# Normalised multi-head attention followed by a gated expert feed-forward layer

A Trainium2 kernel in Tile, and a series of changes to it. Each change is traced through the code, then its result is given.

The kernel normalises two batches of 512 tokens, projects them to 32 query, key and value heads with a seven-product scheme over matrix blocks, and keeps the results in DRAM tiles such as `keptq`, `keptk` and `keptv`. A loop over 64 head and batch pairs then forms scores, subtracts the column maximum, takes exponentials, weights the values and adds the output projection into `ys`, while the remaining value products run between its steps. A residual step and a gated expert layer finish each batch. TensorE multiplies into eight PSUM banks, VectorE and ScalarE empty them, GpSimd forms weight sums and cross-partition maxima, and `nc.sync` issues the DMAs. `IN_ORDER` keeps four engines in the order of the code, and the semaphores derived from tile accesses, together with the slots of each pool, order the rest.

## The inputs

The reference program's inputs, by name, type and shape:

~~~text
L0_attn_hidden_states: float32 [2, 512, 512]
L0_attn_Wq: float32 [512, 4096]
L0_attn_bq: float32 [4096]
L0_attn_Wk: float32 [512, 4096]
L0_attn_bk: float32 [4096]
L0_attn_Wv: float32 [512, 4096]
L0_attn_bv: float32 [4096]
L0_attn_Wo: float32 [4096, 512]
L0_attn_bo: float32 [512]
L0_attn_gq: float32 [4096]
L0_attn_gk: float32 [4096]
L0_ffn_W_base: float32 [512, 512]
L0_ffn_b_base: float32 [512]
L0_ffn_W_gate: float32 [8, 512]
L0_ffn_W_thr: float32 [1, 512]
L0_ffn_b_thr: float32 [1]
L0_ffn_A: float32 [8, 16, 512]
L0_ffn_B: float32 [8, 512, 16]
~~~

## The kernel

This version passes the check below.

~~~python
from contextlib import ExitStack
import concourse.bass as bass
import concourse.tile as tile
from concourse import mybir
from concourse.bass import ts
from concourse.bass_isa import ReduceOp
from concourse.masks import make_identity
from concourse._compat import with_exitstack
F32 = mybir.dt.float32
AF = mybir.ActivationFunctionType
ALU = mybir.AluOpType
AX = mybir.AxisListType
P = 128
S = 512
D = 512
H = 32
INNER = H * P
NT = S // P
NK = D // P
GH = 4
E, R = 8, 16
ET = mybir.EngineType
IN_ORDER = {ET.PE, ET.DVE, ET.Activation, ET.Pool}
LN_EPS = 1e-5
RMS_EPS = 1e-6
@with_exitstack
def kernel_body(ctx: ExitStack, tc: tile.TileContext, x, wq, wk, wv, wo, vecs, rows, wbase, gates, bexp, out):
    nc = tc.nc
    B = x.shape[0]
    N = H * B
    const = ctx.enter_context(tc.tile_pool(name="const", bufs=1))
    xpool = ctx.enter_context(tc.tile_pool(name="xpool", bufs=B * NT))
    npool = ctx.enter_context(tc.tile_pool(name="npool", bufs=B * NK))
    ypool = ctx.enter_context(tc.tile_pool(name="ypool", bufs=B * NT))
    upool = ctx.enter_context(tc.tile_pool(name="upool", bufs=7))
    vpool = ctx.enter_context(tc.tile_pool(name="vpool", bufs=3 * NT))
    qpool = ctx.enter_context(tc.tile_pool(name="qpool", bufs=5))
    kpool = ctx.enter_context(tc.tile_pool(name="kpool", bufs=5))
    opool = ctx.enter_context(tc.tile_pool(name="opool", bufs=GH * B + 5))
    spool = ctx.enter_context(tc.tile_pool(name="spool", bufs=3))
    tmp = ctx.enter_context(tc.tile_pool(name="tmp", bufs=4))
    wpool = ctx.enter_context(tc.tile_pool(name="wpool", bufs=2))
    hpool = ctx.enter_context(tc.tile_pool(name="hpool", bufs=3))
    small = ctx.enter_context(tc.tile_pool(name="small", bufs=4))
    psum = ctx.enter_context(tc.tile_pool(name="psum", bufs=4, space=bass.MemoryType.PSUM))
    dram = ctx.enter_context(tc.tile_pool(name="dram", bufs=1, space=bass.MemoryType.DRAM))
    def tt(name):
        return tmp.tile([P, 512], F32, tag="tmp", name=name)
    def wide(name):
        return spool.tile([P, NT, 512], F32, tag="wide", name=name)
    turn_of = [0]
    def pt(name, tag=None):
        if tag is None:
            tag = ("ps", "aux")[turn_of[0] % 2]
            turn_of[0] += 1
        return psum.tile([P, 512], F32, tag=tag, name=name)
    def load_x(b, t, name):
        xt = xpool.tile([P, D], F32, tag="x", name=f"{name}{b}_{t}")
        nc.sync.dma_start(out=xt, in_=x[b, ts(t, P), :])
        return xt
    def load_w(src, name):
        w = wpool.tile([P, 4, 512], F32, tag="w", name=name)
        nc.sync.dma_start(out=w, in_=src.rearrange("(c p) f -> p c f", p=P))
        return w
    xs = [[load_x(b, t, "x") for t in range(NT)] for b in range(B)]
    wq0 = load_w(wq[:, ts(0, GH * P)], "w_q0")
    ident = const.tile([P, P], F32, tag="ident", name="ident")
    make_identity(nc, ident)
    ones = const.tile([P, P], F32, tag="ones", name="ones")
    nc.gpsimd.memset(ones, 1.0)
    epst = const.tile([P, 3], F32, tag="epst", name="epst")
    nc.gpsimd.memset(epst[:, 0:1], LN_EPS)
    nc.gpsimd.memset(epst[:, 1:2], RMS_EPS)
    nc.gpsimd.memset(epst[:, 2:3], P * RMS_EPS)
    vec = const.tile([P, 5, H], F32, tag="vec", name="vec")
    nc.sync.dma_start(out=vec, in_=vecs)
    bq, bk, bv = (vec[:, i, :] for i in range(3))
    row = const.tile([P, 2 * D + 1], F32, tag="row", name="row")
    nc.sync.dma_start(out=row, in_=rows.partition_broadcast(P))
    bo_b, bbase_b, bthr = row[:, 0:D], row[:, D : 2 * D], row[:, 2 * D : 2 * D + 1]
    nbthr = const.tile([P, 1], F32, tag="nbthr", name="nbthr")
    def norms(srcs, name):
        waiting = []
        def ready():
            i, mv, rs = waiting.pop(0)
            nc.vector.reciprocal(rs, rs)
            shift = small.tile([P, 1], F32, tag="shift", name=f"shift_{name}_{i}")
            nc.vector.scalar_tensor_tensor(shift, mv[:, 0:1], -1.0, rs, ALU.mult, ALU.mult)
            return i, rs, shift
        for i, src in enumerate(srcs):
            st = small.tile([P, 6], F32, tag="st", name=f"st_{name}_{i}")
            mv = small.tile([P, 2], F32, tag="mv", name=f"mv_{name}_{i}")
            nc.vector.bn_stats(st, src)
            nc.vector.bn_aggr(mv, st)
            rs = small.tile([P, 1], F32, tag="rs", name=f"rs_{name}_{i}")
            nc.scalar.activation(rs, mv[:, 1:2], AF.Sqrt, bias=epst[:, 0:1], scale=1.0)
            waiting.append((i, mv, rs))
            if i > 0:
                yield ready()
        yield ready()
    def norm_transposed(tiles, name, tag):
        n = wide(f"n_{name}")
        pss = [pt(f"nt_{name}_{c}", tag) for c in range(NK)]
        for i, rs, shift in norms(tiles, name):
            nc.scalar.activation(n[:, i, :], tiles[i], AF.Identity, bias=shift, scale=rs)
            for c in range(NK):
                nc.tensor.transpose(pss[c][:, ts(i, P)], n[:, i, ts(c, P)], ident)
        outs = []
        for c in range(NK):
            o = npool.tile([P, 512], F32, tag="nT", name=f"nT_{name}_{c}")
            if c % 2 == 0:
                nc.vector.tensor_copy(o, pss[c])
            else:
                nc.scalar.copy(o, pss[c])
            outs.append(o)
        return outs
    def token_sums(xTs):
        (b11, b21), (b12, b22) = ((xT[0:2], xT[2:4]) for xT in xTs)
        t1, t2, t3, t4 = (
            [xpool.tile([P, 512], F32, tag="x", name=f"t{i + 1}_{c}") for c in range(2)] for i in range(4)
        )
        for c in range(2):
            nc.vector.tensor_tensor(t1[c], b12[c], b11[c], ALU.subtract)
            nc.vector.tensor_tensor(t2[c], b22[c], t1[c], ALU.subtract)
            nc.vector.tensor_tensor(t3[c], b22[c], b12[c], ALU.subtract)
            nc.vector.tensor_tensor(t4[c], b21[c], t2[c], ALU.subtract)
        return [t1, t2, t3, t4]
    def weight_sums(w, name):
        a11, a12, a21, a22 = w[:, 0:2, 0:256], w[:, 2:4, 0:256], w[:, 0:2, 256:512], w[:, 2:4, 256:512]
        out = [vpool.tile([P, 2, 256], F32, tag="v", name=f"s{i + 1}_{name}") for i in range(4)]
        s1, s2, s3, s4 = out
        nc.gpsimd.tensor_tensor(s1, a21, a22, ALU.add)
        nc.gpsimd.tensor_tensor(s2, s1, a11, ALU.subtract)
        nc.gpsimd.tensor_tensor(s3, a11, a21, ALU.subtract)
        nc.gpsimd.tensor_tensor(s4, a12, s2, ALU.subtract)
        return [a11, a12, a22] + out
    def project(xTs, sums, w_src, bias, step, name, pools, keep, accs, parts, between=lambda: None):
        G = H // GH
        begun = set()
        for g in range(G):
            a11, a12, a22, s1, s2, s3, s4 = parts
            if g + 1 < G:
                w = load_w(w_src[:, ts(g + 1, GH * P)], f"w_{name}{g + 1}")
                parts = weight_sums(w, f"{name}{g + 1}")
            def product(i, a, x, j):
                ps = pt(f"p{i}_{name}{g}_{j}")
                for c in range(2):
                    nc.tensor.matmul(ps, a[:, c, ts(j, P)], x[c], start=(c == 0), stop=(c == 1))
                return ps
            def column(v, j):
                return v[:, g * GH + j : g * GH + j + 1]
            def tile_of(what, j):
                return opool.tile([P, 512], F32, tag="o", name=f"{what}_{name}{g}_{j}")
            def head(b, j):
                pool, tag = pools[j // 2 if len(pools) > 1 else 0]
                return pool.tile([P, 512], F32, tag=tag, name=f"{name}{b}_{g * GH + j}")
            def keep_it(o, b, j):
                h = g * GH + j
                if b not in begun:
                    begun.add(b)
                    nc.scalar.activation(accs[b], o, AF.Square)
                else:
                    sq = tt(f"sq_{name}{b}_{h}")
                    nc.scalar.activation(sq, o, AF.Square)
                    nc.gpsimd.tensor_tensor(accs[b], accs[b], sq, ALU.add)
                nc.sync.dma_start(out=keep[b, h], in_=o)
            two = range(2)
            u1 = [tile_of("u1", j) for j in two]
            for j in two:
                ps = product(1, a11, xTs[0][0:2], j)
                nc.scalar.activation(u1[j], ps, AF.Identity, bias=column(bias, j), scale=1.0)
            for j in two:
                ps = product(2, a12, xTs[0][2:4], j)
                o = head(0, j)
                nc.vector.tensor_tensor(o, ps, u1[j], ALU.add)
                keep_it(o, 0, j)
            if len(xTs) < B:
                xTs.append(norm_transposed(xs[1], "a1", "aux"))
                sums.extend(token_sums(xTs))
            t1, t2, t3, t4 = sums
            between()
            u2 = [tile_of("u2", j) for j in two]
            for j in two:
                ps = product(6, s2, t2, j)
                nc.vector.tensor_tensor(u2[j], ps, u1[j], ALU.add)
            between()
            u3 = [tile_of("u3", j) for j in two]
            for j in two:
                ps = product(7, s3, t3, j)
                nc.vector.scalar_tensor_tensor(u3[j], ps, column(step, j), u2[j], ALU.add, ALU.add)
            between()
            for j in two:
                ps = product(4, a22, t4, j)
                o = head(0, j + 2)
                nc.vector.tensor_tensor(o, ps, u3[j], ALU.add)
                keep_it(o, 0, j + 2)
            between()
            for j in two:
                ps = product(5, s1, t1, j)
                o = head(1, j + 2)
                nc.vector.tensor_tensor(o, ps, u3[j], ALU.add)
                nc.vector.tensor_tensor(u2[j], ps, u2[j], ALU.add)
                keep_it(o, 1, j + 2)
            between()
            for j in two:
                ps = product(3, s4, xTs[1][2:4], j)
                o = head(1, j)
                nc.vector.tensor_tensor(o, ps, u2[j], ALU.add)
                keep_it(o, 1, j)
            yield g
    def attention():
        xTs = [norm_transposed(xs[0], "a0", "aux")]
        nc.vector.tensor_scalar(nbthr, bthr, -1.0, None, ALU.mult)
        gqk = const.tile([P, H], F32, tag="gqk", name="gqk")
        nc.vector.tensor_tensor(gqk, vec[:, 3, :], vec[:, 4, :], ALU.mult)
        same = const.tile([P, 4, 32], F32, tag="same", name="same")
        for i in range(4):
            rows32 = slice(32 * i, 32 * i + 32)
            for j in range(4):
                nc.vector.tensor_copy(same[rows32, j, :], ident[rows32, rows32])
        rqs = [ypool.tile([P, 512], F32, tag="y", name=f"rq{b}") for b in range(B)]
        rks = [const.tile([P, NT], F32, tag=f"rk{b}", name=f"rk{b}") for b in range(B)]
        keptq = dram.tile([B, H, P, 512], F32, tag="q", name="keptq")
        keptk = dram.tile([B, H, P, 512], F32, tag="k", name="keptk")
        G = GH * B
        NG = H // GH
        accq = [ypool.tile([P, 512], F32, tag="y", name=f"accq{b}") for b in range(B)]
        acck = [ypool.tile([P, 512], F32, tag="y", name=f"acck{b}") for b in range(B)]
        steps = const.tile([P, 2, H], F32, tag="steps", name="steps")
        for i in range(2):
            of, to = (v.rearrange("p (g j) -> p g j", j=GH) for v in (vec[:, i, :], steps[:, i, :]))
            nc.vector.tensor_tensor(to[:, :, 0:2], of[:, :, 2:4], of[:, :, 0:2], ALU.subtract)
        keptw = dram.tile([NG // 2, 4, 2, P, 512], F32, tag="w", name="keptw")
        wvq = wv.rearrange("(k c p) (q f) -> k c p q f", p=P, c=2, f=512)
        def value_sums(p, c):
            a11, a12, a21, a22 = ws = [kpool.tile([P, 512], F32, tag="k", name=f"a{i}_v{p}_{c}") for i in range(4)]
            for w, (q, k) in zip(ws, ((0, 0), (0, 1), (1, 0), (1, 1))):
                nc.sync.dma_start(out=w, in_=wvq[k, c, :, 2 * p + q, :])
            s1, s3, s4 = a22, a21, a12
            s2 = kpool.tile([P, 512], F32, tag="k", name=f"s2_v{p}_{c}")
            nc.gpsimd.tensor_tensor(s1, a21, a22, ALU.add)
            nc.gpsimd.tensor_tensor(s2, s1, a11, ALU.subtract)
            nc.gpsimd.tensor_tensor(s3, a11, a21, ALU.subtract)
            nc.gpsimd.tensor_tensor(s4, a12, s2, ALU.subtract)
            for i, w in enumerate((s1, s2, s3, s4)):
                nc.sync.dma_start(out=keptw[p, i, c], in_=w)
        keptqs = dram.tile([B, H, P, 512], F32, tag="qs", name="keptqs")
        scale_steps = []
        def scale_some():
            for _ in range(2):
                if scale_steps:
                    scale_steps.pop(0)()
        def scalings():
            fours = {}
            def four_of(n):
                g, b = divmod(n, B)
                q4 = fours[n] = wide(f"q4_{b}_{g}")
                nc.sync.dma_start(out=q4, in_=keptq[b, ts(g, GH)].rearrange("h p f -> p h f"))
            def scaled(n, j):
                g, b = divmod(n, B)
                q, h = fours[n][:, j, :], g * GH + j
                nc.vector.scalar_tensor_tensor(q, q, gqk[:, h : h + 1], rqs[b], ALU.mult, ALU.mult)
                nc.sync.dma_start(out=keptqs[b, h], in_=q)
                if j == GH - 1 and n + 3 < NG * B:
                    four_of(n + 3)
            for n in range(3):
                four_of(n)
            return [lambda n=n, j=j: scaled(n, j) for n in range(NG * B) for j in range(GH)]
        sums4 = []
        for g in project(xTs, sums4, wq, bq, steps[:, 0, :], "q", [(qpool, "q")], keptq, accq, weight_sums(wq0, "q0")):
            if g == NG - 2:
                k_parts = weight_sums(load_w(wk[:, ts(0, GH * P)], "w_k0"), "k0")
            value_sums(g // 2, g % 2)
        for g in project(xTs, sums4, wk, bk, steps[:, 1, :], "k", [(kpool, "k"), (upool, "u")], keptk, acck, k_parts, between=scale_some):
            if g == 0:
                for b in range(B):
                    ssq = pt(f"ssq{b}")
                    nc.tensor.matmul(ssq, ones, accq[b], start=True, stop=True)
                    nc.scalar.activation(rqs[b], ssq, AF.Sqrt, bias=epst[:, 1:2], scale=1.0 / INNER)
                    nc.vector.reciprocal(rqs[b], rqs[b])
                scale_steps.extend(scalings())
        def key_scales(b):
            ssk = pt(f"ssk{b}")
            for t in range(NT):
                nc.tensor.matmul(ssk[:, t : t + 1], acck[b][:, ts(t, P)], ones[:, 0:1], start=True, stop=True)
            nc.scalar.activation(rks[b], ssk[:, 0:NT], AF.Sqrt, bias=epst[:, 2:3], scale=float(P) / INNER)
            nc.vector.reciprocal(rks[b], rks[b])
        vs, wos = {}, {}
        def load_wo(g):
            wos[g] = load_w(wo[ts(g, GH * P), :], f"wo{g}")
        keptv = dram.tile([B, H // GH, NT, P, 512], F32, tag="v", name="keptv")
        def values():
            t1, t2, t3, t4 = sums4
            (b11, b21), (_, b22) = ((xT[0:2], xT[2:4]) for xT in xTs)
            def weights(p, i):
                w = hpool.tile([P, 2, 512], F32, tag="h", name=f"w{i}_v{p}")
                if i in (1, 2, 4):
                    q, k = ((0, 0), (0, 1), None, (1, 1))[i - 1]
                    nc.sync.dma_start(out=w, in_=wvq[k, :, :, 2 * p + q, :].rearrange("c p f -> p c f"))
                else:
                    nc.sync.dma_start(out=w, in_=keptw[p, {5: 0, 6: 1, 7: 2, 3: 3}[i]].rearrange("c p f -> p c f"))
                return w
            order = ((1, b11), (2, b21), (6, t2), (7, t3), (4, t4), (5, t1), (3, b22))
            todo = [(p, tiles, i, x) for p in range(NG // 2) for tiles in ((0, 1), (2, 3)) for i, x in order]
            ws = [weights(p, i) for p, _, i, _ in todo[0:2]]
            u1, u2, u3 = {}, {}, {}
            for n, (p, tiles, i, x) in enumerate(todo):
                w = ws.pop(0)
                if n + 2 < len(todo):
                    ws.append(weights(todo[n + 2][0], todo[n + 2][2]))
                for t in tiles:
                    ps = pt(f"v{i}_{p}_{t}", "aux")
                    for c in range(2):
                        nc.tensor.matmul(ps, x[c][:, ts(t, P)], w[:, c, :], start=(c == 0), stop=(c == 1))
                    def tile_of(what):
                        return upool.tile([P, 512], F32, tag="u", name=f"{what}_v{p}_{t}")
                    def exits(i=i, p=p, t=t, ps=ps, tile_of=tile_of):
                        def keep(b, half, u):
                            o = tile_of(f"o{b}{half}")
                            nc.vector.tensor_tensor(o, ps, u, ALU.add)
                            nc.sync.dma_start(out=keptv[b, 2 * p + half, t], in_=o)
                        if i == 1:
                            u1[t] = tile_of("u1")
                            nc.scalar.copy(u1[t], ps)
                        elif i == 2:
                            keep(0, 0, u1[t])
                        elif i == 6:
                            u2[t] = u1[t]
                            nc.vector.tensor_tensor(u2[t], ps, u1[t], ALU.add)
                        elif i == 7:
                            u3[t] = tile_of("u3")
                            nc.vector.tensor_tensor(u3[t], ps, u2[t], ALU.add)
                        elif i == 4:
                            keep(0, 1, u3[t])
                        elif i == 5:
                            keep(1, 1, u3[t])
                            nc.vector.tensor_tensor(u2[t], ps, u2[t], ALU.add)
                        else:
                            keep(1, 0, u2[t])
                    yield exits
        def fetch_v(b, g):
            for t in range(NT):
                v = vpool.tile([P, 512], F32, tag="v", name=f"v{b}_{g}_{t}")
                nc.sync.dma_start(out=v, in_=keptv[b, g, t])
                vs[b, g, t] = v
        qs, kk = {}, {}
        def fetch(i):
            h, b = divmod(i, B)
            k = kpool.tile([P, 512], F32, tag="k", name=f"kh{b}_{h}")
            nc.sync.dma_start(out=k, in_=keptk[b, h])
            q = qpool.tile([P, 512], F32, tag="q", name=f"qh{b}_{h}")
            nc.sync.dma_start(out=q, in_=keptqs[b, h])
            qs[i], kk[i] = q, k
        ss, ms = {}, {}
        def scores(i):
            h, b = divmod(i, B)
            s = wide(f"s{b}_{h}")
            for k in range(NT):
                ps = pt(f"pss{b}_{h}_{k}", "ps")
                nc.tensor.matmul(ps, kk[i][:, ts(k, P)], qs[i], start=True, stop=True)
                nc.scalar.activation(s[:, k, :], ps, AF.Copy, scale=rks[b][:, k : k + 1])
            ss[i] = s
        def top_of(i):
            if i == N:
                return
            s = ss[i]
            m = spool.tile([P, 2, 512], F32, tag="m", name=f"m{i}", bufs=1)
            nc.vector.tensor_tensor(m, s[:, 0:2, :], s[:, 2:4, :], ALU.max)
            nc.vector.tensor_tensor(m[:, 0, :], m[:, 0, :], m[:, 1, :], ALU.max)
            ms[i] = tt(f"top{i}")
            nc.gpsimd.partition_all_reduce(ms[i], m[:, 0, :], P, ReduceOp.max)
        def sums(i):
            quarters = small.tile([P, NT, 16], F32, tag="quarters", name=f"quarters{i}")
            nc.vector.tensor_reduce(
                quarters.rearrange("p k j -> p (k j)"),
                ss[i].rearrange("p k (j r) -> p (k j) r", r=32),
                AX.X,
                ALU.add,
                apply_transpose=True,
            )
            part = small.tile([P, 16], F32, tag="part", name=f"part{i}")
            nc.vector.tensor_reduce(part, quarters.rearrange("p k j -> p j k"), AX.X, ALU.add)
            return part
        def reciprocals(i, part):
            psd = pt(f"psd{i}", "ps")
            nc.tensor.matmul(psd[:, 0:16], same.rearrange("p i c -> p (i c)"), part, start=True, stop=True)
            inv = small.tile([P, 16], F32, tag="inv", name=f"inv{i}")
            nc.vector.reciprocal(inv, psd[:, 0:16])
            r = tt(f"r{i}")
            nc.vector.transpose(
                r.rearrange("p (j c) -> p j c", c=32), inv.unsqueeze(2).to_broadcast([P, 16, 32])
            )
            return r
        def below_top(i):
            s, top = ss[i], ms[i]
            nc.vector.tensor_tensor(s, s, top.unsqueeze(1).to_broadcast([P, NT, 512]), ALU.subtract)
        def exponentials(i):
            nc.scalar.activation(ss[i], ss[i], AF.Exp)
        os = {}
        def weighted(i):
            h, b = divmod(i, B)
            g, j = divmod(h, GH)
            po = pt(f"o{b}_{h}", "aux")
            for k in range(NT):
                nc.tensor.matmul(po, vs[b, g, k][:, ts(j, P)], ss[i][:, k, :], start=(k == 0), stop=(k == NT - 1))
            return po
        def divided(i, po, r):
            h, b = divmod(i, B)
            o = opool.tile([P, 512], F32, tag="o", name=f"oh{b}_{h}")
            nc.vector.tensor_tensor(o, po, r, ALU.mult)
            nc.scalar.activation(o, o, AF.Identity, bias=bv[:, h : h + 1], scale=1.0)
            os[b, h] = o
        ys = [ypool.tile([P, 512], F32, tag="y", name=f"y{n}") for n in range(B * NT)]
        def outward(g, n, tag=None):
            b, t = divmod(n, NT)
            ps = pt(f"psy{b}_{g}_{t}", tag or "aux")
            for j in range(GH):
                o = os[b, g * GH + j]
                nc.tensor.matmul(ps, o[:, ts(t, P)], wos[g][:, j, :], start=(j == 0), stop=(j == GH - 1))
            return lambda: nc.vector.tensor_tensor(ys[n], ps, bo_b if g == 0 else ys[n], ALU.add)
        v_steps = values()
        for n in range(28):
            next(v_steps)()
            if n in (2, 4):
                key_scales(n // 2 - 1)
            if n == 12:
                for i in range(3):
                    fetch(i)
            if n == 18:
                scores(0)
                top_of(0)
        for b in range(B):
            fetch_v(b, 0)
        left = 28 * (NG // 2 - 1)
        po = None
        for i in range(N):
            g, n = divmod(i, G)
            if i + 3 < N:
                fetch(i + 3)
            if n == 2:
                load_wo(g)
            if n >= G - 2 and g + 1 < NG:
                fetch_v(n - G + 2, g + 1)
            part = sums(i - 1) if i > 0 else None
            below_top(i)
            if i + 1 < N:
                scores(i + 1)
            exponentials(i)
            if i > 0:
                divided(i - 1, po, reciprocals(i - 1, part))
            exits = []
            want = 28 * (i + 1) // G if i < G else 28 + 56 * (i + 1 - G) // (5 * G - 4)
            while left and 84 - left < want:
                exits.append(next(v_steps))
                left -= 1
            adds = [outward(g - 1, n)] if g > 0 else []
            top_of(i + 1)
            for work in exits + adds:
                work()
            po = weighted(i)
        divided(N - 1, po, reciprocals(N - 1, sums(N - 1)))
        again = [[kpool.tile([P, 512], F32, tag="k", name=f"xr{b}_{t}") for t in range(NT)] for b in range(B)]
        for b in range(B):
            for t in range(NT):
                nc.sync.dma_start(out=again[b][t], in_=x[b, ts(t, P), :])
        wb = load_w(wbase, "wb")
        bexp_sb = hpool.tile([P, 2, 512], F32, tag="h", name="bexp_sb")[:, 0, :]
        gate_sb = hpool.tile([P, 1024], F32, tag="h", name="gate_sb")[:, 0 : NK * (E * R + E + 1)].rearrange(
            "p (c f) -> p c f", c=NK
        )
        nc.sync.dma_start(out=gate_sb, in_=gates.rearrange("(c p) f -> p c f", p=P))
        nc.sync.dma_start(out=bexp_sb, in_=bexp)
        adds = [outward(NG - 1, n, "ps") for n in range(NT)]
        for add in adds:
            add()
        adds = [outward(NG - 1, NT + n, "aux") for n in range(NT)]
        for b in range(B):
            x2 = ys[b * NT : (b + 1) * NT]
            for _ in residual(again[b], x2, f"r{b}"):
                pass
            if b == 0:
                first = ffn(0, x2, wb, gate_sb, bexp_sb)
                next(first)
                for add in adds:
                    add()
                next(first)
            else:
                second = ffn(1, x2, wb, gate_sb, bexp_sb)
                for part in (second, first, first, second, second):
                    next(part)
                for _ in first:
                    pass
                for _ in second:
                    pass
    def residual(xts, ys, name):
        waiting = []
        def add():
            i, rs = waiting.pop(0)
            nc.vector.scalar_tensor_tensor(ys[i], ys[i], rs, xts[i], ALU.mult, ALU.add)
            return i
        for i, rs, shift in norms(ys, name):
            nc.scalar.activation(xts[i], xts[i], AF.Identity, bias=shift, scale=1.0)
            if waiting:
                yield add()
            waiting.append((i, rs))
        yield add()
    def ffn(b, xs, w, gate_sb, bexp_sb):
        xT = norm_transposed(xs, f"f{b}", "ps" if b == 0 else "aux")
        yield
        hs = wide(f"hs{b}")[:, :, 0 : E * R + E + 1]
        for t in range(NT):
            ps = pt(f"hg{b}_{t}", "aux")
            for c in range(NK):
                nc.tensor.matmul(
                    ps[:, 0 : E * R + E + 1], xT[c][:, ts(t, P)], gate_sb[:, c, :], start=(c == 0), stop=(c == NK - 1)
                )
            nc.scalar.copy(hs[:, t, :], ps[:, 0 : E * R + E + 1])
        pss = []
        for t in range(NT):
            ps = pt(f"f{b}_{t}", "ps")
            for c in range(NK):
                nc.tensor.matmul(ps, xT[c][:, ts(t, P)], w[:, c, :], start=(c == 0), stop=False)
            pss.append(ps)
        yield
        def sm(name, n=NT):
            return small.tile([P, n], F32, tag=name, name=f"{name}{b}", bufs=1)
        def per_token(v):
            return v.unsqueeze(2).to_broadcast([P, NT, E])
        gl = hs[:, :, E * R : E * R + E]
        mx = sm("gmx")
        nc.vector.tensor_reduce(mx, gl, AX.X, ALU.max)
        ew = small.tile([P, NT, E], F32, tag="ew", name=f"ew{b}", bufs=1)
        nc.vector.tensor_tensor(ew, gl, per_token(mx), ALU.subtract)
        nc.scalar.activation(ew, ew, AF.Exp)
        thr = sm("thr")
        nc.scalar.activation(thr, hs[:, :, E * R + E], AF.Exp, bias=nbthr, scale=-1.0)
        nc.vector.tensor_scalar(thr, thr, 8.0, 8.0, ALU.mult, ALU.add)
        nc.vector.reciprocal(thr, thr)
        se = sm("gse")
        nc.vector.tensor_reduce(se, ew, AX.X, ALU.add)
        nc.vector.reciprocal(se, se)
        nc.vector.tensor_tensor(ew, ew, per_token(se), ALU.mult)
        nc.vector.tensor_tensor(ew, ew, per_token(thr), ALU.subtract)
        nc.vector.tensor_scalar(ew, ew, 0.0, None, ALU.max)
        ws = sm("gws")
        nc.vector.tensor_reduce(ws, ew, AX.X, ALU.add)
        iz = sm("giz")
        nc.vector.tensor_scalar(iz, ws, 0.0, None, ALU.is_equal)
        nc.vector.tensor_tensor(ws, ws, iz, ALU.add)
        nc.vector.reciprocal(ws, ws)
        nc.vector.tensor_scalar(ws, ws, 2.0, None, ALU.mult)
        nc.vector.tensor_tensor(ew, ew, per_token(ws), ALU.mult)
        pst = pt(f"hT{b}", "aux")
        for t in range(NT):
            hw = tt(f"hw{b}_{t}")
            nc.vector.tensor_tensor(
                hw[:, 0 : E * R].rearrange("p (e r) -> p e r", r=R),
                hs[:, t, 0 : E * R].rearrange("p (e r) -> p e r", r=R),
                ew[:, t, :].unsqueeze(2).to_broadcast([P, E, R]),
                ALU.mult,
            )
            nc.tensor.transpose(pst[:, ts(t, P)], hw[:, 0:P], ident)
        yield
        hT = tt(f"hwT{b}")
        nc.scalar.copy(hT, pst)
        zs = []
        for t in range(NT):
            nc.tensor.matmul(pss[t], hT[:, ts(t, P)], bexp_sb, start=False, stop=True)
            z = vpool.tile([P, 512], F32, tag="v", name=f"z{b}_{t}")
            nc.vector.tensor_tensor(z, pss[t], bbase_b, ALU.add)
            zs.append(z)
        yield
        for t in residual(xs, zs, f"z{b}"):
            nc.sync.dma_start(out=out[b, ts(t, P), :], in_=zs[t])
    with tc.manual_schedule(engines=IN_ORDER):
        attention()
def kernel(
    L0_attn_hidden_states, L0_attn_Wq, L0_attn_bq, L0_attn_Wk, L0_attn_bk, L0_attn_Wv, L0_attn_bv, L0_attn_Wo,
    L0_attn_bo, L0_attn_gq, L0_attn_gk, L0_ffn_W_base, L0_ffn_b_base, L0_ffn_W_gate, L0_ffn_W_thr, L0_ffn_b_thr,
    L0_ffn_A, L0_ffn_B,
):
    import numpy as np
    import concourse.bacc as bacc
    from concourse.bass_utils import run_bass_kernel_spmd
    head_vectors = [L0_attn_bq, L0_attn_bk, L0_attn_bv, L0_attn_gq, L0_attn_gk]
    arrays = {
        "x": L0_attn_hidden_states,
        "wq": L0_attn_Wq,
        "wk": L0_attn_Wk,
        "wv": L0_attn_Wv,
        "wo": L0_attn_Wo,
        "vecs": np.stack([np.asarray(v).reshape(H, P).T for v in head_vectors], axis=1),
        "rows": np.concatenate([np.asarray(v).reshape(-1) for v in (L0_attn_bo, L0_ffn_b_base, L0_ffn_b_thr)]),
        "wbase": np.asarray(L0_ffn_W_base).T,
        "gates": np.concatenate(
            [np.asarray(L0_ffn_A).reshape(E * R, D), np.asarray(L0_ffn_W_gate), np.asarray(L0_ffn_W_thr)], axis=0
        ).T,
        "bexp": np.asarray(L0_ffn_B).transpose(0, 2, 1).reshape(E * R, D),
    }
    arrays = {f"in_{k}": np.ascontiguousarray(v) for k, v in arrays.items()}
    shape = arrays["in_x"].shape
    nc = bacc.Bacc("TRN2", target_bir_lowering=False, num_devices=1)
    args = [nc.dram_tensor(k, v.shape, mybir.dt.from_np(v.dtype), kind="ExternalInput").ap() for k, v in arrays.items()]
    args.append(nc.dram_tensor("out", shape, F32, kind="ExternalOutput").ap())
    with tile.TileContext(nc) as tc:
        kernel_body(tc, *args)
    r = run_bass_kernel_spmd(nc, [arrays], core_ids=[0])
    return r.results[0]["out"]
~~~

## The check

Each version is built for the chip and then run in the instruction-level simulator with its race detector on. The run must end, and the outputs must be finite and agree with the reference within bounds. A version can fail by a data race (a PSUM bank conflict among them), a semaphore race, a deadlock, NaN or inf, wrong values, a read of memory that it has not written, or a refusal by the build. The simulator fills memory that was never written with NaN and refuses most reads of bytes that still belong to an earlier tile. Tile gives a tile its slot at its first write; tiles of one tag take their slots in the order in which the code first writes them, while other ready work may be reordered; a deadlock over slots is found when the kernel is built.

## Change 1, to the kernel above

~~~diff
--- before.py
+++ after.py
@@ -134,9 +134,10 @@
         nc.gpsimd.tensor_tensor(s3, a11, a21, ALU.subtract)
         nc.gpsimd.tensor_tensor(s4, a12, s2, ALU.subtract)
         return [a11, a12, a22] + out
-    def project(xTs, sums, w_src, bias, step, name, pools, keep, accs, parts, between=lambda: None):
+    def project(xTs, sums, w_src, bias, step, name, pool, keep, accs, w, between=lambda: None):
         G = H // GH
         begun = set()
+        parts = weight_sums(w, f"{name}0")
         for g in range(G):
             a11, a12, a22, s1, s2, s3, s4 = parts
             if g + 1 < G:
@@ -152,8 +153,7 @@
             def tile_of(what, j):
                 return opool.tile([P, 512], F32, tag="o", name=f"{what}_{name}{g}_{j}")
             def head(b, j):
-                pool, tag = pools[j // 2 if len(pools) > 1 else 0]
-                return pool.tile([P, 512], F32, tag=tag, name=f"{name}{b}_{g * GH + j}")
+                return pool.tile([P, 512], F32, tag=name, name=f"{name}{b}_{g * GH + j}")
             def keep_it(o, b, j):
                 h = g * GH + j
                 if b not in begun:
@@ -245,40 +245,29 @@
             for i, w in enumerate((s1, s2, s3, s4)):
                 nc.sync.dma_start(out=keptw[p, i, c], in_=w)
         keptqs = dram.tile([B, H, P, 512], F32, tag="qs", name="keptqs")
-        scale_steps = []
+        def scaled(i):
+            h, b = divmod(i, B)
+            q = qpool.tile([P, 512], F32, tag="q", name=f"qr{b}_{h}")
+            nc.sync.dma_start(out=q, in_=keptq[b, h])
+            nc.vector.scalar_tensor_tensor(q, q, gqk[:, h : h + 1], rqs[b], ALU.mult, ALU.mult)
+            nc.sync.dma_start(out=keptqs[b, h], in_=q)
+        pending = []
         def scale_some():
             for _ in range(2):
-                if scale_steps:
-                    scale_steps.pop(0)()
-        def scalings():
-            fours = {}
-            def four_of(n):
-                g, b = divmod(n, B)
-                q4 = fours[n] = wide(f"q4_{b}_{g}")
-                nc.sync.dma_start(out=q4, in_=keptq[b, ts(g, GH)].rearrange("h p f -> p h f"))
-            def scaled(n, j):
-                g, b = divmod(n, B)
-                q, h = fours[n][:, j, :], g * GH + j
-                nc.vector.scalar_tensor_tensor(q, q, gqk[:, h : h + 1], rqs[b], ALU.mult, ALU.mult)
-                nc.sync.dma_start(out=keptqs[b, h], in_=q)
-                if j == GH - 1 and n + 3 < NG * B:
-                    four_of(n + 3)
-            for n in range(3):
-                four_of(n)
-            return [lambda n=n, j=j: scaled(n, j) for n in range(NG * B) for j in range(GH)]
+                if pending:
+                    scaled(pending.pop(0))
         sums4 = []
-        for g in project(xTs, sums4, wq, bq, steps[:, 0, :], "q", [(qpool, "q")], keptq, accq, weight_sums(wq0, "q0")):
-            if g == NG - 2:
-                k_parts = weight_sums(load_w(wk[:, ts(0, GH * P)], "w_k0"), "k0")
+        for g in project(xTs, sums4, wq, bq, steps[:, 0, :], "q", qpool, keptq, accq, wq0):
             value_sums(g // 2, g % 2)
-        for g in project(xTs, sums4, wk, bk, steps[:, 1, :], "k", [(kpool, "k"), (upool, "u")], keptk, acck, k_parts, between=scale_some):
+        wk0 = load_w(wk[:, ts(0, GH * P)], "w_k0")
+        for g in project(xTs, sums4, wk, bk, steps[:, 1, :], "k", kpool, keptk, acck, wk0, between=scale_some):
             if g == 0:
                 for b in range(B):
                     ssq = pt(f"ssq{b}")
                     nc.tensor.matmul(ssq, ones, accq[b], start=True, stop=True)
                     nc.scalar.activation(rqs[b], ssq, AF.Sqrt, bias=epst[:, 1:2], scale=1.0 / INNER)
                     nc.vector.reciprocal(rqs[b], rqs[b])
-                scale_steps.extend(scalings())
+                pending.extend(range(N))
         def key_scales(b):
             ssk = pt(f"ssk{b}")
             for t in range(NT):
@@ -364,22 +353,24 @@
             if i == N:
                 return
             s = ss[i]
-            m = spool.tile([P, 2, 512], F32, tag="m", name=f"m{i}", bufs=1)
-            nc.vector.tensor_tensor(m, s[:, 0:2, :], s[:, 2:4, :], ALU.max)
-            nc.vector.tensor_tensor(m[:, 0, :], m[:, 0, :], m[:, 1, :], ALU.max)
+            m = tt(f"m{i}")
+            nc.vector.tensor_tensor(m, s[:, 0, :], s[:, 1, :], ALU.max)
+            nc.vector.tensor_tensor(m, m, s[:, 2, :], ALU.max)
+            nc.vector.tensor_tensor(m, m, s[:, 3, :], ALU.max)
             ms[i] = tt(f"top{i}")
-            nc.gpsimd.partition_all_reduce(ms[i], m[:, 0, :], P, ReduceOp.max)
+            nc.gpsimd.partition_all_reduce(ms[i], m, P, ReduceOp.max)
         def sums(i):
-            quarters = small.tile([P, NT, 16], F32, tag="quarters", name=f"quarters{i}")
-            nc.vector.tensor_reduce(
-                quarters.rearrange("p k j -> p (k j)"),
-                ss[i].rearrange("p k (j r) -> p (k j) r", r=32),
-                AX.X,
-                ALU.add,
-                apply_transpose=True,
-            )
+            s = ss[i]
+            d = tt(f"d{i}")
+            nc.vector.tensor_tensor(d, s[:, 0, :], s[:, 1, :], ALU.add)
+            nc.vector.tensor_tensor(d, d, s[:, 2, :], ALU.add)
+            nc.vector.tensor_tensor(d, d, s[:, 3, :], ALU.add)
+            return d
+        def turned(i, d):
+            dT = tt(f"dT{i}")
+            nc.vector.transpose(dT, d)
             part = small.tile([P, 16], F32, tag="part", name=f"part{i}")
-            nc.vector.tensor_reduce(part, quarters.rearrange("p k j -> p j k"), AX.X, ALU.add)
+            nc.vector.tensor_reduce(part, dT.rearrange("p (j r) -> p j r", r=32), AX.X, ALU.add)
             return part
         def reciprocals(i, part):
             psd = pt(f"psd{i}", "ps")
@@ -441,7 +432,7 @@
                 load_wo(g)
             if n >= G - 2 and g + 1 < NG:
                 fetch_v(n - G + 2, g + 1)
-            part = sums(i - 1) if i > 0 else None
+            part = turned(i - 1, sums(i - 1)) if i > 0 else None
             below_top(i)
             if i + 1 < N:
                 scores(i + 1)
@@ -458,7 +449,7 @@
             for work in exits + adds:
                 work()
             po = weighted(i)
-        divided(N - 1, po, reciprocals(N - 1, sums(N - 1)))
+        divided(N - 1, po, reciprocals(N - 1, turned(N - 1, sums(N - 1))))
         again = [[kpool.tile([P, 512], F32, tag="k", name=f"xr{b}_{t}") for t in range(NT)] for b in range(B)]
         for b in range(B):
             for t in range(NT):
~~~

This change scales each q head through its own `qpool` tile, feeds all key heads from `kpool`, calls `weight_sums` inside `project`, and forms the column maxima and sums in `tmp` tiles `m`, `d` and `dT`. Two things are to be checked: whether four `tmp` slots serve `m`, `top`, `d`, `dT` and `r` in write order, and whether `scale_some` empties `pending` before `fetch` reads `keptqs`.

`m0`, `top0`, `m1` and `top1` fill the four slots by the end of trip 0. Each later trip writes `d`, `dT`, `r`, `m` and `top` in that order, the last trip without `m` and `top`, each in a slot freed by an earlier tile. In trip 1 `d` and `dT` follow `m0` and `top0`, whose readers stand before that trip. From trip 2 on, the tile four writes back is for `d` the previous `dT`, read last by the `tensor_reduce` into `part`; for `dT` the previous `r`, read by `divided`; for `r` the previous `m`, read by `partition_all_reduce`; for `m` the previous `top`, read by `below_top(i)`; for `top` this trip's `d`, read by `nc.vector.transpose`. All five readers stand earlier in the code than the waiting write, so no circle forms.

`project` calls `between()` five times a group, and `scale_some` runs `scaled` at most twice per call. `pending.extend(range(N))` adds 64 entries after group 0, when `rqs` is ready. Groups 1 to 7 offer 70 runs, and the last four entries go in group 7. `fetch` first runs at `n == 12` of the later `v_steps` loop, so every `keptqs` store precedes its load.

Verdict: it passes the check.

Result: the version passed the check.

## Change 2, on top of change 1

~~~diff
--- before.py
+++ after.py
@@ -38,7 +38,7 @@
     kpool = ctx.enter_context(tc.tile_pool(name="kpool", bufs=5))
     opool = ctx.enter_context(tc.tile_pool(name="opool", bufs=GH * B + 5))
     spool = ctx.enter_context(tc.tile_pool(name="spool", bufs=3))
-    tmp = ctx.enter_context(tc.tile_pool(name="tmp", bufs=4))
+    tmp = ctx.enter_context(tc.tile_pool(name="tmp", bufs=6))
     wpool = ctx.enter_context(tc.tile_pool(name="wpool", bufs=2))
     hpool = ctx.enter_context(tc.tile_pool(name="hpool", bufs=3))
     small = ctx.enter_context(tc.tile_pool(name="small", bufs=4))
~~~

This change raises the `tmp` pool from four buffers to six, so that tiles of tag `tmp` share six slots. Two things are to be checked: whether all the pools together, with six `tmp` slots, fit in the SBUF bytes usable in each partition, and whether each `tmp` slot passes to a later tile only after the last reader of the earlier one, such as `below_top` for `top`.

With tiles rounded up to 32 bytes, `const` takes 6,816 bytes, or 6.65625 KiB. `xpool`, `npool` and `ypool` take 16 KiB each, `upool` 14, `vpool` 24, `qpool` and `kpool` 10 each, `opool` 26, the three `wide` tiles of `spool` 24, `tmp` now 12, `wpool` 16 and `hpool` 12. `small` adds 1.28125 KiB, which makes 203.9375. The Trainium skill's page "SBUF — State Buffer" gives about 208 KiB usable per partition, so everything fits.

Trips 1 to 62 of the head loop write `d`, `dT`, `r`, `m` and `top`; trip 0 writes only `m` and `top`, and trip 63 only `d`, `dT` and `r`. With six slots a write finds one free once the tile six places back and all before it are released. In trip 1 `d` and `dT` follow two `sq` tiles that `project` has finished with, and `r`, `m` and `top` follow `m0`, `top0` and `m1`. From trip 2 on the tile six places back is for `d` the `top` that `below_top` read in the trip before, for `dT` the previous `d`, for `r` the previous `dT`, for `m` the previous `r`, and for `top` the previous `m`. Their readers, which are `below_top`, `transpose`, `tensor_reduce`, `divided` and `partition_all_reduce`, all stand earlier in the code. A slot is released only after every access to its tile, so no write overtakes a reader or waits on later work.

Verdict: it passes the check.

Result: the version passed the check.

## Change 3, on top of change 1

~~~diff
--- before.py
+++ after.py
@@ -134,10 +134,9 @@
         nc.gpsimd.tensor_tensor(s3, a11, a21, ALU.subtract)
         nc.gpsimd.tensor_tensor(s4, a12, s2, ALU.subtract)
         return [a11, a12, a22] + out
-    def project(xTs, sums, w_src, bias, step, name, pool, keep, accs, w, between=lambda: None):
+    def project(xTs, sums, w_src, bias, step, name, pool, keep, accs, parts, between=lambda: None):
         G = H // GH
         begun = set()
-        parts = weight_sums(w, f"{name}0")
         for g in range(G):
             a11, a12, a22, s1, s2, s3, s4 = parts
             if g + 1 < G:
@@ -257,10 +256,11 @@
                 if pending:
                     scaled(pending.pop(0))
         sums4 = []
-        for g in project(xTs, sums4, wq, bq, steps[:, 0, :], "q", qpool, keptq, accq, wq0):
+        for g in project(xTs, sums4, wq, bq, steps[:, 0, :], "q", qpool, keptq, accq, weight_sums(wq0, "q0")):
+            if g == NG - 2:
+                k_parts = weight_sums(load_w(wk[:, ts(0, GH * P)], "w_k0"), "k0")
             value_sums(g // 2, g % 2)
-        wk0 = load_w(wk[:, ts(0, GH * P)], "w_k0")
-        for g in project(xTs, sums4, wk, bk, steps[:, 1, :], "k", kpool, keptk, acck, wk0, between=scale_some):
+        for g in project(xTs, sums4, wk, bk, steps[:, 1, :], "k", kpool, keptk, acck, k_parts, between=scale_some):
             if g == 0:
                 for b in range(B):
                     ssq = pt(f"ssq{b}")
~~~

This change passes ready-made `parts` to `project` and issues the load of `w_k0` and its `weight_sums` inside the query loop, at `g == NG - 2`. Two things are to be checked: whether the two `wpool` slots let `w_k0` be written while the last query group still needs its own weights, and whether the twelve `vpool` slots hold every set of sums alive at that point.

`w_q0` to `w_q7` are eight loads, and `w_k0` is the ninth through two `wpool` slots. Group 6 loads `w_q7` before its own products, so when the loop body runs at `g == NG - 2`, which is 6, the slots hold `w_q6` and `w_q7`. `w_k0` takes the slot of `w_q6`, whose readers are its `weight_sums` call and products 1, 2 and 4 of group 6, all placed before `yield g`. The load waits for them, and `w_q7` stays in place for group 7.

Each `weight_sums` call writes four `vpool` tiles, so twelve slots hold three sets. The `k0` set is the ninth and takes the slots of the `q5` set, which products 3, 5, 6 and 7 of group 5 read last. The `q6` and `q7` sets keep the other eight slots. The `k0` sums on GpSimd wait only for work that stands before them, so group 7 is not blocked in a circle. `k_parts` is bound before the key `project` receives it.

Verdict: it passes the check.

Result: the version passed the check.

## Change 4, on top of change 2

~~~diff
--- before.py
+++ after.py
@@ -36,7 +36,7 @@
     vpool = ctx.enter_context(tc.tile_pool(name="vpool", bufs=3 * NT))
     qpool = ctx.enter_context(tc.tile_pool(name="qpool", bufs=5))
     kpool = ctx.enter_context(tc.tile_pool(name="kpool", bufs=5))
-    opool = ctx.enter_context(tc.tile_pool(name="opool", bufs=GH * B + 5))
+    opool = ctx.enter_context(tc.tile_pool(name="opool", bufs=GH * B + 8))
     spool = ctx.enter_context(tc.tile_pool(name="spool", bufs=3))
     tmp = ctx.enter_context(tc.tile_pool(name="tmp", bufs=6))
     wpool = ctx.enter_context(tc.tile_pool(name="wpool", bufs=2))
@@ -420,8 +420,8 @@
             if n == 18:
                 scores(0)
                 top_of(0)
-        for b in range(B):
-            fetch_v(b, 0)
+                for b in range(B):
+                    fetch_v(b, 0)
         left = 28 * (NG // 2 - 1)
         po = None
         for i in range(N):
@@ -440,7 +440,7 @@
             if i > 0:
                 divided(i - 1, po, reciprocals(i - 1, part))
             exits = []
-            want = 28 * (i + 1) // G if i < G else 28 + 56 * (i + 1 - G) // (5 * G - 4)
+            want = 28 * (i + 1) // G if i < G else 28 + 56 * (i + 1 - G) // (5 * G)
             while left and 84 - left < want:
                 exits.append(next(v_steps))
                 left -= 1
~~~

This change gives `opool` three more buffers, moves the first `fetch_v` calls into the `n == 18` branch, and divides by `5 * G` in `want`. Two things are to be checked: whether every `keptv` tile is stored before the `fetch_v` that loads it, at `n == 18` and under the new `want`, and whether all pools, with the larger `opool`, fit in the usable SBUF of a partition.

The 28 steps of the `v_steps` loop take products 1, 2, 6, 7, 4, 5, 3 for `tiles` (0, 1) at `n` 0 to 13 and for (2, 3) at `n` 14 to 27. Product 3 calls `keep(1, 0, u2[t])`, so `keptv[1, 0, 2]` and `keptv[1, 0, 3]` are stored at `n` 26 and 27. The moved `fetch_v(1, 0)` loads both at `n == 18`, before any store. With `5 * G` equal to 40, `want` is only 82 at `i` 46, so the load of `keptv[1, 6, 2]` and `keptv[1, 6, 3]` at `i` 47 also precedes their stores. Both faults would take effect only when the program runs.

Pools are placed in the build, which comes first. `opool` now has 16 slots of 2 KiB, or 32 KiB. The pools from `const` to `wpool` take 6.65625 + 48 + 14 + 24 + 20 + 32 + 24 + 12 + 16 = 196.65625 KiB. The Trainium skill's page "SBUF — State Buffer" gives about 208 KiB usable, which leaves about 11.3. `hpool` comes next and needs three slots of 4 KiB, or 12, so it cannot be placed.

Verdict: the build refuses it.

Result: the version was refused by the build.

~~~text
ValueError: Not enough space for pool "hpool" with 12 kb per partition, max_allocated=0 in MemoryType.SB. There was 11.1875 kb per partition left
  Pool allocated at kernel.py:43
  line 597, in kernel: kernel_body(tc, *args)
~~~

## Change 5, to the kernel above

~~~diff
--- before.py
+++ after.py
@@ -38,7 +38,7 @@
     kpool = ctx.enter_context(tc.tile_pool(name="kpool", bufs=5))
     opool = ctx.enter_context(tc.tile_pool(name="opool", bufs=GH * B + 5))
     spool = ctx.enter_context(tc.tile_pool(name="spool", bufs=3))
-    tmp = ctx.enter_context(tc.tile_pool(name="tmp", bufs=4))
+    tmp = ctx.enter_context(tc.tile_pool(name="tmp", bufs=6))
     wpool = ctx.enter_context(tc.tile_pool(name="wpool", bufs=2))
     hpool = ctx.enter_context(tc.tile_pool(name="hpool", bufs=3))
     small = ctx.enter_context(tc.tile_pool(name="small", bufs=4))
~~~

This change raises the `tmp` pool from four buffers to six and leaves every other pool, including `spool` with its separate `m` tile, at its size. Two things are to be checked: whether each `tmp` slot passes to a later tile only after the last reader of the earlier one, and whether all the pools together, with six `tmp` slots, fit in the SBUF bytes usable in each partition.

The head loop writes at most two `tmp` tiles per trip: `r` of `i - 1` in `reciprocals`, then `top` of `i + 1` in `top_of`. `divided` reads `r` in the same trip, and `below_top` reads `top` in the next one. Six slots span three trips, and a slot is released only after every access to its tile, so both readers stand ahead of the reuse. This place holds.

`const` takes 6.65625 KiB, `xpool`, `npool` and `ypool` 48 together, `upool` 14, `vpool` 24, `qpool` and `kpool` 20, `opool` 26. `spool` takes 28, because `m` adds 4 KiB to three `wide` tiles of 8. `tmp` takes 12, `wpool` 16 and `hpool` 12, which makes 206.65625. `small` comes last: 512 bytes for `st`, `mv`, `rs` and `shift`, 1,024 for `quarters`, 512 for `part` and `inv`, and 288 for the `bufs=1` tiles, or 2.28125 KiB. The sum is 208.9375 KiB, while the Trainium skill's page "SBUF — State Buffer" gives about 208 usable, so `small` finds no room.

Verdict: the build refuses it.

Result: the version was refused by the build.

~~~text
ValueError: Not enough space for pool "small" with 2.28125 kb per partition, max_allocated=0 in MemoryType.SB. There was 1.1875 kb per partition left
  Pool allocated at kernel.py:44
  line 606, in kernel: kernel_body(tc, *args)
~~~

## Change 6, on top of change 3

~~~diff
--- before.py
+++ after.py
@@ -38,7 +38,7 @@
     kpool = ctx.enter_context(tc.tile_pool(name="kpool", bufs=5))
     opool = ctx.enter_context(tc.tile_pool(name="opool", bufs=GH * B + 5))
     spool = ctx.enter_context(tc.tile_pool(name="spool", bufs=3))
-    tmp = ctx.enter_context(tc.tile_pool(name="tmp", bufs=4))
+    tmp = ctx.enter_context(tc.tile_pool(name="tmp", bufs=6))
     wpool = ctx.enter_context(tc.tile_pool(name="wpool", bufs=2))
     hpool = ctx.enter_context(tc.tile_pool(name="hpool", bufs=3))
     small = ctx.enter_context(tc.tile_pool(name="small", bufs=4))
~~~

This change raises the `tmp` pool from four buffers to six in the version that prepares `k_parts` during the query loop. Two things are to be checked: whether the pools together, with six `tmp` slots, fit in the SBUF bytes usable in each partition, and whether `m`, `top`, `d`, `dT` and `r` each keep their `tmp` slot until their last reader is done.

`tmp` grows from 8 to 12 KiB, and `k_parts` lives in `vpool` and `wpool` slots that are counted already. `const` takes 6.65625 KiB; `xpool`, `npool` and `ypool` 48; `upool` 14; `vpool` 24; `qpool` and `kpool` 20; `opool` 26; `spool` 24, since `m` is a `tmp` tile here; `wpool` 16; `hpool` 12; and `small`, which has no `quarters`, 1.28125. The sum is 203.9375 KiB of the roughly 208 that a partition offers, so all pools are placed.

Trip `i` writes `d`, `dT` and `r` of `i - 1`, then `m` and `top` of `i + 1`. `d` is read by `nc.vector.transpose`, `dT` by the `tensor_reduce` into `part`, `r` by `divided`, and `m` by `partition_all_reduce`, each in the trip of its write. `top` is read by `below_top` one trip later, after at most two further `tmp` writes. Release waits for every one of these readers, so each tile keeps its slot long enough.

Verdict: it passes the check.

Result: the version passed the check.
